# A change to a kernel

A Trainium2 kernel in raw Bass. Each change is traced through the code before it is run; then its result is given, and at the end why.

## The inputs

From the reference program:

~~~python
kernel_name = 'mk_decoder_postln_d1_seqx_r4_8b5b1a'
~~~

The reference program's inputs, by name, type and shape:

~~~text
x: float32 [16, 256, 256]
ctx_768: float32 [16, 256, 192]
L0_attn_mu_k: float32 [256]
L0_attn_mu_v: float32 [256]
L0_attn_mu_r: float32 [256]
L0_attn_Wk: float32 [256, 256]
L0_attn_Wv: float32 [256, 256]
L0_attn_Wr: float32 [256, 256]
L0_attn_W_out: float32 [256, 256]
L0_attn_w: float32 [256]
L0_attn_u: float32 [256]
L0_xattn_Wq: float32 [256, 256]
L0_xattn_bq: float32 [256]
L0_xattn_Wk: float32 [192, 256]
L0_xattn_bk: float32 [256]
L0_xattn_Wv: float32 [192, 256]
L0_xattn_bv: float32 [256]
L0_xattn_Wo: float32 [256, 256]
L0_xattn_bo: float32 [256]
L0_ffn_w_gate: float32 [16, 256]
L0_ffn_w1_e: float32 [16, 128, 256]
L0_ffn_w3_e: float32 [16, 128, 256]
L0_ffn_w2_e: float32 [16, 256, 128]
L0_ffn_w1_s: float32 [256, 256]
L0_ffn_w3_s: float32 [256, 256]
L0_ffn_w2_s: float32 [256, 256]
~~~

## The kernel

This version passes the check below. Parts that the changes do not touch are left out, as marked.

~~~python
from contextlib import ExitStack
import numpy as np
import concourse.bass as bass
from concourse import mybir
F32 = mybir.dt.float32
F32R = mybir.dt.float32r
ACT = mybir.ActivationFunctionType
ALU = mybir.AluOpType
AX = mybir.AxisListType
P = 128
L, TOK, D = 16, 256, 256
CKV = 192
CP = CKV // 2
NT = TOK // P
ND = D // P
HEADS, HD = 16, 16
HG = P // HD
E, F = 16, 128
GROUPS, TOPG, TOPK = 4, 2, 4
EG = E // GROUPS
PAIRS = E // 2 + 1
SCALE = float(HD) ** -0.5
CLAMP = 10000.0
EPS = 1e-5
HB = 32
HT = P // HB
NHT = HEADS // HT
WCH = 384
NWCH = 2 * PAIRS * F // WCH
class Step:
    def __init__(self, i, off):
        self.i, self.off = i, off
        self.l = 2 * i + off
        self.half = i + off // 2
        self.par = off % 2
    def plus(self, k):
        return Step(self.i, self.off + k)
class Event:
    def __init__(self, sem, per):
        self.sem, self.per = sem, per
    def at(self, step, k=None):
        return step.l * self.per + (self.per if k is None else k)
def first(step):
    return isinstance(step.l, int) and step.l == 0
TAIL_AT = [1, 2, 3, 4, 5, 6]
MIX_AT = 4
ROUTER_AT = [6, 7, 8]
ROUTER_SIGNALS = [0, 7, 13, 13]
VECS = ["mu_k", "mu_v", "mu_r", "w", "u", "bq", "bk"]
def decoder_layer(nc, x, xT, ctxT, vecs, rows, wproj, wctx, wo, w1, w3, w2, wg, ident, sel, sel2, parity, below, out):
    with ExitStack() as ctx:
        def sb(name, shape, dt=F32):
            return ctx.enter_context(nc.sbuf_tensor(name, shape, dt))
        def bank(name):
            return ctx.enter_context(nc.psum_tensor(name, [P, 512], F32))
        def sem(name):
            return ctx.enter_context(nc.semaphore(name))
        def event(name, per=1):
            return Event(sem(name), per)
        Wp = sb("Wp", [P, 5, ND, D])
        WK, WV, WR, WOUT, WQ = range(5)
# ... lines 62 to 75 left out
        vec = sb("vec", [P, len(VECS), ND])
# ... lines 77 to 79 left out
        decay = sb("decay", [P, ND])
# ... lines 81 to 85 left out
        xTs = sb("xTs", [P, 2, ND, TOK])
        xs = sb("xs", [P, NT, D])
        cT = sb("cT", [CP, 2, TOK])
        dx = sb("dx", [P, ND, TOK])
        mix = sb("mix", [P, 3, ND, TOK])
        ek = sb("ek", [P, ND, TOK])
        ekv = sb("ekv", [P, ND, TOK])
        thr = sb("thr", [P, ND, TOK])
        den = sb("den", [P, ND, TOK])
        num = sb("num", [P, ND, TOK])
        Sd = sb("Sd", [P, ND, TOK])
        Sn = sb("Sn", [P, ND, TOK])
# ... lines 98 to 100 left out
        QT = sb("QT", [P, 2, ND, TOK])
        KT = sb("KT", [P, 2, ND, TOK])
# ... lines 103 to 108 left out
        PT = sb("PT", [P, 2, NT, TOK])
        rT = sb("rT", [HEADS, TOK])
        ao = sb("ao", [P, NHT, TOK])
        gth = sb("gth", [P, NT * E])
        sc = sb("sc", [P, NT, E])
        pair = sb("pair", [P, NT * GROUPS, 6])
        gsum = sb("gsum", [P, NT, GROUPS])
        ggt = sb("ggt", [P, NT, GROUPS, GROUPS])
        geq = sb("geq", [P, NT, GROUPS, GROUPS])
        grank = sb("grank", [P, NT, GROUPS])
        gok = sb("gok", [P, NT, GROUPS])
        msk = sb("msk", [P, NT, E])
        egt = dx[:, :, :].rearrange("p t (i j) -> p t i j", i=E)
        eeq = den[:, :, :].rearrange("p t (i j) -> p t i j", i=E)
        erank = sb("erank", [P, NT, E])
        wsel = sb("wsel", [P, NT, E])
        wsum = sb("wsum", [P, NT])
        wrec = sb("wrec", [P, NT])
        x2 = sb("x2", [P, 2, NT, D])
        x2T = sb("x2T", [P, 2, 2, ND, TOK], F32R)
        comb = sb("comb", [P, NT, 2, E])
        combh = sb("combh", [2 * E, TOK], F32R)
# ... lines 131 to 139 left out
        def cols(b, n=2):
            return b[:, :].rearrange("p (n c) -> p n c", n=n)
# ... lines 142 to 148 left out
        s_zero = sem("s_zero")
        s_ew = sem("s_ew")
        s_decay = sem("s_decay")
        s_qs = sem("s_qs")
        s_qb = sem("s_qb")
        s_xT = [sem("s_xT0"), sem("s_xT1")]
        s_x = sem("s_x")
        s_ctx = sem("s_ctx")
        s_out = [sem("s_out0"), sem("s_out1")]
        d_dx = event("d_dx")
        d_mix = event("d_mix", 3)
        p_kvr = event("p_kvr", 3)
        a_ek = event("a_ek")
        d_ekv = event("d_ekv")
        a_thr = event("a_thr")
        d_den = event("d_den", 2)
        d_state = event("d_state", 2)
        d_rden = event("d_rden", 2)
        d_num = event("d_num")
        d_wkv = event("d_wkv")
        p_wout = event("p_wout")
        d_z1 = event("d_z1")
        d_x1 = event("d_x1")
        g_x1b = event("g_x1b")
        p_x1T = event("p_x1T")
        a_x1T = event("a_x1T")
# ... lines 175 to 223 left out
        block = ctx.enter_context(nc.Block())
        def last_bodies(body):
            body(Step(L // 2, -1), B=True, T=True, C=True, F=True)
            body(Step(L // 2, 0), T=True, C=True, F=True)
            body(Step(L // 2, 1), C=True, F=True)
            body(Step(L // 2, 2), F=True)
        def bodies(eng, body):
            body(Step(0, -1), A=True)
            body(Step(0, 0), A=True, B=True)
            body(Step(0, 1), A=True, B=True, T=True)
            body(Step(0, 2), A=True, B=True, T=True, C=True)
            with eng.Fori(1, (L - 2) // 2) as i:
                body(Step(i, 1), A=True, B=True, T=True, C=True, F=True)
                body(Step(i, 2), A=True, B=True, T=True, C=True, F=True)
            last_bodies(body)
        @block.sync
        def _(sp):
            def load(step):
                p = step.par
                if not first(step):
                    sp.wait_ge(d_mix.sem, d_mix.at(step.plus(-1)))
                sp.dma_start(xTs[:, p], xT[bass.ds(step.l, 1)].rearrange("a (j p) t -> p (a j) t", p=P)).then_inc(s_xT[p], 16)
                if not first(step):
                    sp.wait_ge(p_v.sem, p_v.at(step.plus(-1)))
                sp.dma_start(cT[:, :, :], ctxT[bass.ds(step.l, 1)].rearrange("a (j p) t -> p (a j) t", p=CP)).then_inc(s_ctx, 16)
                if not first(step):
                    sp.wait_ge(d_z1.sem, d_z1.at(step.plus(-1)))
                sp.dma_start(xs[:, :, :], x[bass.ds(step.l, 1)].rearrange("a (t p) d -> p (a t) d", p=P)).then_inc(s_x, 16)
            sp.dma_start(vec[:, :, :], vecs).then_inc(s_const, 16)
            sp.dma_start(par_mask[:, :], parity).then_inc(s_const, 16)
            load(Step(0, 0))
            sp.dma_start(Wp[:, :, :, :], wproj.rearrange("w (j p) d -> p w j d", p=P)).then_inc(s_att, 16)
            sp.dma_start(Wc[:, :, :, :], wctx.rearrange("w (j p) d -> p w j d", p=CP)).then_inc(s_att, 16)
            sp.dma_start(idn[:, :], ident).then_inc(s_const, 16)
            sp.dma_start(bv_row[:, :], rows[0]).then_inc(s_const, 16)
            sp.dma_start(bo_row[:, :], rows[1]).then_inc(s_const, 16)
            sp.dma_start(selh[:, :, :], sel).then_inc(s_const, 16)
            sp.dma_start(sele_raw[:, :], sel2).then_inc(s_const, 16)
            sp.dma_start(lower[:, :, :], below).then_inc(s_const, 16)
            sp.dma_start(Wg[:, :, :], wg.rearrange("(j p) e -> p j e", p=P)).then_inc(s_const, 16)
            sp.dma_start(Wo[:, :, :], wo.rearrange("c p h -> p c h")).then_inc(s_att, 16)
            def body(s, A=False, B=False, T=False, C=False, F=False):
                a, f = s.plus(1), s.plus(-3)
                if A and not (isinstance(a.l, int) and a.l == L - 1):
                    load(a.plus(1))
                if F:
                    sp.wait_ge(d_yo.sem, d_yo.at(f))
                    sp.dma_start(out[bass.ds(f.l, 1)].rearrange("a (t p) d -> p (a t) d", p=P), yo[:, f.par]).then_inc(s_out[f.par], 16)
            def load_experts(w, src):
                for n in range(w * NWCH, (w + 1) * NWCH):
                    if n >= 2:
                        sp.wait_ge(s_split, n - 1)
                    c = (n - w * NWCH) * WCH
                    sp.dma_start(wraw[:, n % 2], src[:, c:c + WCH].rearrange("(j p) f -> p j f", p=P)).then_inc(s_raw[n % 2], 16)
            body(Step(0, -1), A=True)
            load_experts(0, w1)
            body(Step(0, 0), A=True, B=True)
            load_experts(1, w3)
            sp.dma_start(W2[:, :, :], w2.rearrange("c p h -> p c h")).then_inc(s_w2, 16)
            body(Step(0, 1), A=True, B=True, T=True)
            body(Step(0, 2), A=True, B=True, T=True, C=True)
            with sp.Fori(1, (L - 4) // 2) as i:
                body(Step(i, 1), A=True, B=True, T=True, C=True, F=True)
                body(Step(i, 2), A=True, B=True, T=True, C=True, F=True)
            body(Step((L - 4) // 2, 1), A=True, B=True, T=True, C=True, F=True)
            body(Step((L - 4) // 2, 2), A=True, B=True, T=True, C=True, F=True)
            last_bodies(body)
            for p in range(2):
                sp.wait_ge(s_out[p], 16 * L // 2)
        @block.tensor
        def _(pe):
            mm = pe.matmul
            def proj(dst, w, src, n):
                for m in range(ND):
                    for j in range(n):
                        last = mm(dst[:, m, :], w[:, j, m * P:(m + 1) * P], src[:, j, :], start=(j == 0), stop=(j == n - 1))
                return last
            def token_proj(dst, w, src, n):
                for t in range(NT):
                    for j in range(n):
                        last = mm(dst[:, t, :], src[:, j, t * P:(t + 1) * P], w[:, j, :], start=(j == 0), stop=(j == n - 1))
                return last
            def turn(dst, src):
                for j in range(ND):
                    for t in range(NT):
                        last = pe.transpose(dst[:, j, t * P:(t + 1) * P], src[:, t, j * P:(j + 1) * P], idn[:, :])
                return last
            M = cols(bM)
            def split(dst, w, x, js, start=True, stop=True):
                terms = [(j, a, b) for j in js for a, b in ((0, 0), (0, 1), (1, 0))]
                for n, (j, a, b) in enumerate(terms):
                    last = mm(dst, w(a, j), x(b, j), start=(start and n == 0), stop=(stop and n == len(terms) - 1))
                return last
            def a_chunk(s, n, t, c):
                if n == 0:
                    if first(s):
                        pe.wait_ge(s_att, 48)
                    elif c is not None:
                        pe.wait_ge(d_combT.sem, d_combT.at(c))
                    else:
                        pe.wait_ge(a_q.sem, a_q.at(s.plus(-1)))
                    pe.wait_ge(d_mix.sem, d_mix.at(s, 1))
                    proj(M, Wp[:, WK], mix[:, 0], ND).then_inc(p_kvr.sem, 1)
                elif n == 1:
                    pe.wait_ge(d_mix.sem, d_mix.at(s, 2))
                    pe.wait_ge(a_ek.sem, a_ek.at(s))
                    if t is not None:
                        pe.wait_ge(a_rT.sem, a_rT.at(t))
                    proj(M, Wp[:, WV], mix[:, 1], ND).then_inc(p_kvr.sem, 1)
                elif n == 2:
                    pe.wait_ge(d_mix.sem, d_mix.at(s, 3))
                    pe.wait_ge(d_ekv.sem, d_ekv.at(s))
                    if t is not None:
                        pe.wait_ge(d_ao.sem, d_ao.at(t, 1))
                    proj(M, Wp[:, WR], mix[:, 2], ND).then_inc(p_kvr.sem, 1)
                elif n == 3:
                    pe.wait_ge(s_ctx, 16 * (s.l + 1))
                    pe.wait_ge(a_thr.sem, a_thr.at(s))
                    if t is not None:
                        pe.wait_ge(d_ao.sem, d_ao.at(t, 2))
                    proj(M, Wc[:, 0], cT, 2).then_inc(p_k.sem, 1)
                elif n == 4:
                    pe.wait_ge(a_k.sem, a_k.at(s))
                    if t is not None:
                        pe.wait_ge(d_z2.sem, d_z2.at(t))
                    token_proj(M, Wc[:, 1], cT, 2).then_inc(p_v.sem, 1)
                elif n == 5:
                    pe.wait_ge(d_v.sem, d_v.at(s))
                    if t is not None:
                        pe.wait_ge(d_x2T.sem, d_x2T.at(t))
                    pe.wait_ge(d_wkv.sem, d_wkv.at(s))
                    token_proj(M, Wp[:, WOUT], num, ND).then_inc(p_wout.sem, 1)
                elif n == 6:
                    pe.wait_ge(d_x1.sem, d_x1.at(s))
                    if t is not None:
                        pe.wait_ge(a_gate.sem, a_gate.at(t))
                    turn(M, x1).then_inc(p_x1T.sem, 1)
                elif n == 7:
                    pe.wait_ge(a_x1T.sem, a_x1T.at(s))
                    proj(M, Wp[:, WQ], x1T, ND).then_inc(p_q.sem, 1)
            def t_chunk(s, n, a):
                if n == 0:
                    if a is not None:
                        pe.wait_ge(a_ek.sem, a_ek.at(a))
                    else:
                        pe.wait_ge(d_combT.sem, d_combT.at(s.plus(-1)))
                    pe.wait_ge(d_rr.sem, d_rr.at(s))
                    for t in range(NT):
# ... lines 372 to 402 left out
            def turn_combine(s, a):
                if a is not None:
                    pe.wait_ge(a_q.sem, a_q.at(a))
                else:
                    pe.wait_ge(a_gate.sem, a_gate.at(s))
                pe.wait_ge(d_comb.sem, d_comb.at(s))
                for t in range(NT):
                    last = pe.transpose(bM[0:2 * E, t * P:(t + 1) * P], comb[:, t].rearrange("p a e -> p (a e)"), idn[:, :])
                last.then_inc(p_comb.sem, 1)
            def scores(s, h):
# ... lines 413 to 421 left out
                S = cols(bS)
# ... lines 423 to 425 left out
            def turn_probs(s, h):
                pe.wait_ge(a_exp.sem, a_exp.at(s, h + 1))
                if h:
                    pe.wait_ge(a_pt.sem, a_pt.at(s, h))
                turn(cols(bT), Pr[:, h % 2]).then_inc(p_t.sem, 1)
# ... lines 431 to 443 left out
            def gate(s, k):
                if k == 0:
                    pe.wait_ge(d_x2T.sem, d_x2T.at(s))
                    if not first(s):
                        pe.wait_ge(d_t1.sem, d_t1.at(s.plus(-1)))
                else:
                    pe.wait_ge(d_t1.sem, d_t1.at(s, k))
                for i in range(2):
                    c = (2 * k + i) * F
                    last = split(cols(bG)[:, i, :], lambda a, j: W13[:, 0, a, j, c:c + F], lambda b, j: x2T[:, s.par, b, j, :], range(ND))
                last.then_inc(p_g.sem, 1)
            def up(s, k):
                if k:
                    pe.wait_ge(d_t2.sem, d_t2.at(s, k))
                elif not first(s):
                    pe.wait_ge(d_t2.sem, d_t2.at(s.plus(-1)))
                for i in range(2):
                    c = (2 * k + i) * F
                    last = split(cols(bU)[:, i, :], lambda a, j: W13[:, 1, a, j, c:c + F], lambda b, j: x2T[:, s.par, b, j, :], range(ND))
                last.then_inc(p_u.sem, 1)
            def combine(s, k):
                if k == 1:
                    pe.wait_ge(d_combT.sem, d_combT.at(s))
                    if not first(s):
                        pe.wait_ge(d_t3.sem, d_t3.at(s.plus(-1)))
                else:
                    pe.wait_ge(d_t3.sem, d_t3.at(s, k - 1))
                for i in range(2):
                    e = 2 * (k - 1) + i
                    last = mm(cols(bC)[:, i, :], sele[:, e:e + 1].to_broadcast([2 * E, P]), combT[:, s.par, :], start=True, stop=True)
                last.then_inc(p_c.sem, 1)
            def down(s, k):
                if k == 0:
                    pe.wait_ge(d_t2.sem, d_t2.at(s, 1))
                    if not first(s):
                        pe.wait_ge(d_z3.sem, d_z3.at(s.plus(-1)))
                else:
                    pe.wait_ge(d_t3.sem, d_t3.at(s, k))
                for t in range(NT):
                    for c in range(2):
                        last = mm(cols(bY)[:, t, :], hid[:, k % 2, c, t * P:(t + 1) * P], W2[:, 2 * k + c, :],
                                  start=(k == 0 and t == 0 and c == 0), stop=(k == PAIRS - 1 and c == 1), skip_group_check=True)
                last.then_inc(p_y.sem, 1)
            def body(s, A=False, B=False, T=False, C=False, F=False):
                a, t, c, f = s.plus(1), s.plus(-1), s.plus(-2), s.plus(-3)
                for k in range(PAIRS + 1):
                    h = 2 * k
                    heads = B and h < HEADS
                    if heads:
                        scores(s, h)
                    if C and k < PAIRS:
                        gate(c, k)
                    if B and 0 < h <= HEADS:
                        turn_probs(s, h - 1)
                    if C and k < PAIRS:
                        up(c, k)
                    if C and k == 0:
                        turn_combine(c, s if B else None)
                    if T and k in TAIL_AT:
                        t_chunk(t, TAIL_AT.index(k), a if A else None)
                    if B and 0 < h <= HEADS:
                        values(s, h - 1)
                    if heads:
                        scores(s, h + 1)
                    if C and 0 < k < PAIRS:
                        combine(c, k)
                    if heads:
                        turn_probs(s, h)
                    if C and k:
                        down(c, k - 1)
                    if A and k < 8:
                        a_chunk(a, k, t if T else None, c if C else None)
                    if heads:
                        values(s, h)
# ... lines 518 to 531 left out
        def _(act):
            fn = act.activation
            M = bM[:, :]
            def flat(t):
                return t.rearrange("p a b -> p (a b)")
            act.wait_ge(s_const, 16 * 9)
            fn(ew[:, :], vec[:, 3, :], ACT.Exp).then_inc(s_ew, 1)
            fn(eu[:, :], vec[:, 4, :], ACT.Exp)
            act.wait_ge(s_ew, 1)
            fn(decay[:, :], ew[:, :], ACT.Exp, scale=-1.0).then_inc(s_decay, 1)
            act.wait_ge(s_qb, 1)
            def a_chunk(s, n):
                if n == 0:
                    act.wait_ge(p_kvr.sem, p_kvr.at(s, 1))
                    fn(flat(ek[:, :, :]), M, ACT.Exp).then_inc(a_ek.sem, 1)
                elif n == 2:
                    act.wait_ge(p_kvr.sem, p_kvr.at(s, 3))
                    fn(flat(thr[:, :, :]), M, ACT.Tanh, scale=0.5).then_inc(a_thr.sem, 1)
                elif n == 3:
                    act.wait_ge(p_k.sem, p_k.at(s))
                    for j in range(ND):
                        last = fn(KT[:, s.par, j, :], cols(bM)[:, j, :], ACT.Identity, bias=vec[:, 6, j:j + 1])
                    last.then_inc(a_k.sem, 1)
                elif n == 6:
                    act.wait_ge(p_x1T.sem, p_x1T.at(s))
                    fn(flat(x1T[:, :, :]), M, ACT.Copy).then_inc(a_x1T.sem, 1)
                elif n == 7:
                    act.wait_ge(p_q.sem, p_q.at(s))
                    if not first(s):
                        act.wait_ge(p_s.sem, p_s.at(s.plus(-1)))
                    for hp in range(2):
                        for j in range(ND):
                            last = fn(QT[:, hp, j, :], cols(bM)[:, j, :], ACT.Identity,
                                      bias=qbias[:, hp, j:j + 1], scale=qscale[:, hp:hp + 1])
                    last.then_inc(a_q.sem, 1)
            def exps(s, h):
                act.wait_ge(d_max.sem, d_max.at(s, h + 1))
                if h >= 2:
                    act.wait_ge(p_t.sem, p_t.at(s, h - 1))
                for t in range(NT):
                    last = fn(Pr[:, h % 2, t, :], Sc[:, h % 2, t, :], ACT.Exp, bias=nmx[:, h, t:t + 1], accum_out=rs[:, s.par, t, h:h + 1])
                last.then_inc(a_exp.sem, 1)
            def copy_probs(s, h):
                act.wait_ge(p_t.sem, p_t.at(s, h + 1))
                if h >= 2:
                    act.wait_ge(p_av.sem, p_av.at(s, h - 1))
                fn(flat(PT[:, h % 2]), bT[:, :], ACT.Copy).then_inc(a_pt.sem, 1)
            def copy_out(s, half):
                act.wait_ge(p_av.sem, p_av.at(s, HEADS // 2 * (half + 1)))
                if half == 0 and not first(s):
                    act.wait_ge(p_wo.sem, p_wo.at(s.plus(-1)))
                fn(flat(ao[:, 2 * half:2 * half + 2, :]), bO[:, :], ACT.Copy).then_inc(a_o.sem, 1)
            def t_chunk(s, n):
                if n == 0:
                    act.wait_ge(p_rT.sem, p_rT.at(s))
                    fn(rT[:, :], bM[0:HEADS, 0:TOK], ACT.Copy).then_inc(a_rT.sem, 1)
                elif n == 4:
                    act.wait_ge(p_x2T.sem, p_x2T.at(s))
                    fn(flat(x2T[:, s.par, 0]), M, ACT.Copy).then_inc(a_x2T.sem, 1)
                elif n == 5:
                    act.wait_ge(p_gate.sem, p_gate.at(s))
                    fn(gth[:, :], bM[:, 0:NT * E], ACT.Tanh, scale=0.5).then_inc(a_gate.sem, 1)
            def body(s, A=False, B=False, T=False, C=False, F=False):
                a, t, c, f = s.plus(1), s.plus(-1), s.plus(-2), s.plus(-3)
                for k in range(PAIRS + 1):
                    h = 2 * k
                    heads = B and h < HEADS
                    if C and k < PAIRS:
                        act.wait_ge(p_g.sem, p_g.at(c, k + 1))
                        if k:
                            act.wait_ge(d_t2.sem, d_t2.at(c, k))
                        elif not first(c):
                            act.wait_ge(d_t2.sem, d_t2.at(c.plus(-1)))
                        fn(flat(tg[:, :, :]), bG[:, :], ACT.Tanh, scale=0.5).then_inc(a_tg.sem, 1)
                    if B and 0 < h <= HEADS:
                        copy_probs(s, h - 1)
                    if heads:
                        exps(s, h)
                    if T and k in TAIL_AT:
                        t_chunk(t, TAIL_AT.index(k))
                    if B and h in (HEADS // 2, HEADS):
                        copy_out(s, h // (HEADS // 2) - 1)
                    if C and k == 0:
                        act.wait_ge(p_comb.sem, p_comb.at(c))
                        fn(combh[:, :], bM[0:2 * E, 0:TOK], ACT.Copy).then_inc(a_comb.sem, 1)
                    if heads:
                        copy_probs(s, h)
                        exps(s, h + 1)
                    if A and k < 8:
                        a_chunk(a, k)
            bodies(act, body)
        @block.vector
        def _(dve):
            stt, tt, ts = dve.scalar_tensor_tensor, dve.tensor_tensor, dve.tensor_scalar
            M = cols(bM)
            def flat(t):
                return t.rearrange("p a b -> p (a b)")
            def moments(n, s, src):
                for t in range(NT):
                    last = dve.bn_stats(st[:, n, t, :], src[:, t, :])
                last.then_inc(d_st[n].sem, 1)
                dve.wait_ge(s_zero, 1)
                dve.wait_ge(d_st[n].sem, d_st[n].at(s))
                for t in range(NT):
                    last = dve.bn_aggr(mv[:, n, t, :], st[:, n, t, :])
                last.then_inc(d_mv[n].sem, 1)
                dve.wait_ge(d_mv[n].sem, d_mv[n].at(s))
                ts(vpe[:, n, :], mv[:, n, :, 1], EPS, None, ALU.add).then_inc(d_vpe[n].sem, 1)
            def norm(n, s, src, dst, done):
                dve.wait_ge(g_rstd[n].sem, g_rstd[n].at(s))
                for t in range(NT):
                    last = ts(dst[:, t, :], src[:, t, :], mv[:, n, t, 0:1], rstd[:, n, t:t + 1], ALU.subtract, ALU.mult)
                last.then_inc(done.sem, 1)
# ... lines 645 to 649 left out
            dve.wait_ge(s_const, 16 * 9)
            ts(qscale[:, :], par_mask[:, :], SCALE, None, ALU.mult).then_inc(s_qs, 1)
            dve.wait_ge(s_zero, 1)
            dve.wait_ge(s_qs, 1)
            for hp in range(2):
                last = ts(qbias[:, hp, :], vec[:, 5, :], qscale[:, hp:hp + 1], None, ALU.mult)
            last.then_inc(s_qb, 1)
            dve.tensor_copy(sele[:, :], sele_raw[:, 0:E]).then_inc(s_small, 1)
            ts(minus_low[:, :], sele_raw[:, E:E + 1], -1.0, None, ALU.mult).then_inc(s_small, 1)
            dve.tensor_copy(Wgs[:, 0], Wg[:, :, :]).then_inc(s_small, 1)
            dve.wait_ge(s_small, 3)
            tt(Wgs[:, 1], Wg[:, :, :], Wgs[:, 0].bitcast(F32), ALU.subtract).then_inc(s_small, 1)
            dve.wait_ge(s_decay, 1)
            def mixes(s):
                dve.wait_ge(s_xT[s.par], 16 * (s.half + 1))
                now, before = xTs[:, s.par], xTs[:, 1 - s.par]
                tt(dx[:, :, :], now, before, ALU.subtract).then_inc(d_dx.sem, 1)
                dve.wait_ge(d_dx.sem, d_dx.at(s))
                for m in range(3):
                    for j in range(ND):
                        last = stt(mix[:, m, j, :], dx[:, j, :], vec[:, m, j:j + 1], before[:, j, :], ALU.mult, ALU.add)
                    last.then_inc(d_mix.sem, 1)
            def a_chunk(s, n):
                if n == 1:
                    dve.wait_ge(p_kvr.sem, p_kvr.at(s, 2))
                    dve.wait_ge(a_ek.sem, a_ek.at(s))
                    tt(ekv[:, :, :], ek[:, :, :], M, ALU.mult).then_inc(d_ekv.sem, 1)
                    for j in range(ND):
                        last = stt(den[:, j, :], ek[:, j, :], eu[:, j:j + 1], Sd[:, j, :], ALU.mult, ALU.add)
                    last.then_inc(d_den.sem, 1)
                    dve.wait_ge(d_ekv.sem, d_ekv.at(s))
                    for j in range(ND):
                        last = stt(num[:, j, :], ekv[:, j, :], eu[:, j:j + 1], Sn[:, j, :], ALU.mult, ALU.add)
                    last.then_inc(d_den.sem, 1)
                elif n == 2:
                    dve.wait_ge(d_den.sem, d_den.at(s))
                    for j in range(ND):
                        last = stt(Sd[:, j, :], Sd[:, j, :], decay[:, j:j + 1], ek[:, j, :], ALU.mult, ALU.add)
                    last.then_inc(d_state.sem, 1)
                    for j in range(ND):
                        last = stt(Sn[:, j, :], Sn[:, j, :], decay[:, j:j + 1], ekv[:, j, :], ALU.mult, ALU.add)
                    last.then_inc(d_state.sem, 1)
                elif n == 3:
                    dve.wait_ge(a_thr.sem, a_thr.at(s))
                    dve.reciprocal(den[:, 0, :], den[:, 0, :]).then_inc(d_rden.sem, 1)
                    stt(flat(num[:, :, :]), flat(thr[:, :, :]), 1.0, flat(num[:, :, :]), ALU.add, ALU.mult).then_inc(d_num.sem, 1)
                elif n == 4:
                    dve.wait_ge(p_v.sem, p_v.at(s))
                    for t in range(NT):
                        last = tt(Vs[:, s.par, t, 0:D], bv_row[:, :], M[:, t, :], ALU.add)
                    last.then_inc(d_v.sem, 1)
                    dve.reciprocal(den[:, 1, :], den[:, 1, :]).then_inc(d_rden.sem, 1)
                    dve.wait_ge(d_rden.sem, d_rden.at(s))
                    dve.wait_ge(d_num.sem, d_num.at(s))
                    tt(num[:, :, :], num[:, :, :], den[:, :, :], ALU.mult).then_inc(d_wkv.sem, 1)
                elif n == 5:
                    dve.wait_ge(p_wout.sem, p_wout.at(s))
                    if not first(s):
                        dve.wait_ge(p_x1T.sem, p_x1T.at(s.plus(-1)))
                        dve.wait_ge(g_x1b.sem, g_x1b.at(s.plus(-1)))
                    dve.wait_ge(s_x, 16 * (s.l + 1))
                    stt(x1[:, :, :], M, 0.5, xs[:, :, :], ALU.mult, ALU.add).then_inc(d_z1.sem, 1)
                    dve.wait_ge(d_z1.sem, d_z1.at(s))
                    moments(0, s, x1)
            def clip(s, h):
                dve.wait_ge(p_s.sem, p_s.at(s, h + 1))
                if h >= 2:
                    dve.wait_ge(a_exp.sem, a_exp.at(s, h - 1))
                ts(flat(Sc[:, h % 2]), bS[:, :], CLAMP, -CLAMP, ALU.min, ALU.max).then_inc(d_clip.sem, 1)
                dve.wait_ge(d_clip.sem, d_clip.at(s, h + 1))
                dve.tensor_reduce(nmx[:, h, :], Sc[:, h % 2], AX.X, ALU.max, negate=True).then_inc(d_max.sem, 1)
            def t_chunk(s, n):
                if n == 0:
                    dve.wait_ge(a_exp.sem, a_exp.at(s))
                    dve.reciprocal(flat(rr[:, :, :]), flat(rs[:, s.par])).then_inc(d_rr.sem, 1)
                elif n in (1, 2):
                    dve.wait_ge(p_R.sem, p_R.at(s, n))
                    dve.wait_ge(a_o.sem, a_o.at(s))
                    half = ao[:, 2 * (n - 1):2 * n, :]
                    tt(half, half, M, ALU.mult).then_inc(d_ao.sem, 1)
                elif n == 3:
                    dve.wait_ge(p_wo.sem, p_wo.at(s))
                    dve.wait_ge(g_x1b.sem, g_x1b.at(s))
                    tt(x2[:, s.par], x1b[:, s.par], M, ALU.add).then_inc(d_z2.sem, 1)
                elif n == 4:
                    dve.wait_ge(a_x2T.sem, a_x2T.at(s))
                    tt(x2T[:, s.par, 1], M, x2T[:, s.par, 0].bitcast(F32), ALU.subtract).then_inc(d_x2T.sem, 1)
            def router(s, part):
                step = [ROUTER_SIGNALS[part]]
                def did(ins):
                    step[0] += 1
                    ins.then_inc(d_gate.sem, 1)
                    return step[0]
                def after(k):
                    dve.wait_ge(d_gate.sem, d_gate.at(s, k))
                v = sc[:, :, :].rearrange("p t (g e) -> p (t g) e", e=EG)
                def ranks(val, gt, eq, rank, n):
                    for t in range(NT):
                        vj = val[:, t, :].rearrange("p (a e) -> p a e", a=1).to_broadcast([P, n, n])
                        vi = val[:, t, :].rearrange("p (e a) -> p e a", a=1).to_broadcast([P, n, n])
                        tt(gt[:, t], vj, vi, ALU.is_gt)
                        last = tt(eq[:, t], vj, vi, ALU.is_equal)
                    k = did(last)
                    after(k)
                    for t in range(NT):
                        last = tt(eq[:, t], eq[:, t], lower[:, 0:n, 0:n], ALU.mult)
                    after(did(last))
                    after(did(tt(gt.rearrange("p t i j -> p (t i j)"), gt.rearrange("p t i j -> p (t i j)"),
                                 eq.rearrange("p t i j -> p (t i j)"), ALU.add)))
                    did(dve.tensor_reduce(rank, gt.rearrange("p t i j -> p (t i) j"), AX.X, ALU.add))
                if part == 0:
                    dve.wait_ge(a_gate.sem, a_gate.at(s))
                    after(did(ts(flat(sc[:, :, :]), gth[:, :], 0.5, 0.5, ALU.mult, ALU.add)))
                    for n, (i, j) in enumerate([(0, 1), (0, 2), (0, 3), (1, 2), (1, 3), (2, 3)]):
                        last = tt(pair[:, :, n:n + 1], v[:, :, i:i + 1], v[:, :, j:j + 1], ALU.add)
                    after(did(last))
                    after(did(dve.tensor_reduce(gsum[:, :, :].rearrange("p t g -> p (t g)"), pair[:, :, :], AX.X, ALU.max)))
                    ranks(gsum, ggt[:, :, :, :], geq[:, :, :, :], grank[:, :, :].rearrange("p t g -> p (t g)"), GROUPS)
                elif part == 1:
                    after(step[0])
                    after(did(ts(gok[:, :, :], grank[:, :, :], float(TOPG) - 0.5, 2.0, ALU.is_lt, ALU.mult)))
                    m4 = msk[:, :, :].rearrange("p t (g e) -> p (t g) e", e=EG)
                    g4 = gok[:, :, :].rearrange("p t (g a) -> p (t g) a", a=1).to_broadcast([P, NT * GROUPS, EG])
                    after(did(tt(m4, v, g4, ALU.mult)))
                    ranks(msk, egt, eeq, erank[:, :, :].rearrange("p t e -> p (t e)"), E)
                else:
                    after(step[0])
                    for t in range(NT):
                        last = stt(wsel[:, t, :], erank[:, t, :], float(TOPK) - 0.5, sc[:, t, :], ALU.is_lt, ALU.mult,
                                   accum_out=wsum[:, t:t + 1])
                    last.then_inc(d_wsel.sem, 1)
                    dve.wait_ge(d_wsel.sem, d_wsel.at(s))
                    ts(wrec[:, :], wsum[:, :], 1e-6, None, ALU.add).then_inc(d_wsum.sem, 1)
                    dve.wait_ge(d_wsum.sem, d_wsum.at(s))
                    dve.reciprocal(wrec[:, :], wrec[:, :]).then_inc(d_wrec.sem, 1)
                    dve.wait_ge(d_wrec.sem, d_wrec.at(s))
                    for t in range(NT):
                        for n in range(2):
                            last = ts(comb[:, t, n, :], wsel[:, t, :], wrec[:, t:t + 1], None, ALU.mult)
                    last.then_inc(d_comb.sem, 1)
                assert step[0] == ROUTER_SIGNALS[part + 1], step[0]
            def hidden_gate(s, k):
                dve.wait_ge(a_tg.sem, a_tg.at(s, k + 1))
                t1 = flat(tg[:, :, :])
                stt(t1, t1, 1.0, bG[:, :], ALU.add, ALU.mult).then_inc(d_t1.sem, 1)
            def hidden_up(s, k):
                dve.wait_ge(d_t1.sem, d_t1.at(s, k + 1))
                dve.wait_ge(p_u.sem, p_u.at(s, k + 1))
                if k >= 2:
                    dve.wait_ge(p_y.sem, p_y.at(s, k - 1))
                elif not first(s):
                    dve.wait_ge(p_y.sem, p_y.at(s.plus(-1)))
                tt(flat(hid[:, k % 2]), flat(tg[:, :, :]), bU[:, :], ALU.mult).then_inc(d_t2.sem, 1)
            def hidden_combine(s, k):
                h = flat(hid[:, k % 2])
                dve.wait_ge(p_c.sem, p_c.at(s, k))
                dve.wait_ge(d_t2.sem, d_t2.at(s, k + 1))
                tt(h, h, bC[:, :], ALU.mult).then_inc(d_t3.sem, 1)
            def last_sum(s):
                dve.wait_ge(p_y.sem, p_y.at(s))
                if not (isinstance(s.l, int) and s.l < 2):
                    dve.wait_ge(s_out[s.par], 16 * s.half)
                stt(yo[:, s.par], cols(bY), 0.5, x2[:, s.par], ALU.mult, ALU.add).then_inc(d_z3.sem, 1)
            def body(s, A=False, B=False, T=False, C=False, F=False, mix_next=True):
                a, t, c, f = s.plus(1), s.plus(-1), s.plus(-2), s.plus(-3)
                for k in range(PAIRS + 1):
                    h = 2 * k
                    heads = B and h < HEADS
                    if heads:
                        clip(s, h)
                    if A and k == 6:
                        norm(0, a, x1, x1, d_x1)
                    if T and k == TAIL_AT[3] + 1:
                        norm(1, t, x2[:, t.par], x2[:, t.par], d_x2)
                    if F and k == 2:
                        norm(2, f, yo[:, f.par], yo[:, f.par], d_yo)
                    if C and k < PAIRS:
                        hidden_gate(c, k)
                        hidden_up(c, k)
                    if C and k == 0:
                        dve.wait_ge(a_comb.sem, a_comb.at(c))
                        stt(combT[:, c.par, :], combh[:, :].bitcast(F32), minus_low[:, :], bM[0:2 * E, 0:TOK], ALU.mult, ALU.add).then_inc(d_combT.sem, 1)
                    if T and k == 0:
                        t_chunk(t, 0)
                    if T and k > 1 and k in TAIL_AT:
                        t_chunk(t, TAIL_AT.index(k))
                    if F and k == 0:
                        last_sum(f)
                    if heads:
                        clip(s, h + 1)
                    if C and 0 < k < PAIRS:
                        hidden_combine(c, k)
                    if F and k == 1:
                        dve.wait_ge(d_z3.sem, d_z3.at(f))
                        moments(2, f, yo[:, f.par])
                    if T and k == TAIL_AT[3]:
                        dve.wait_ge(d_z2.sem, d_z2.at(t))
                        moments(1, t, x2[:, t.par])
                    if T and k in ROUTER_AT:
                        router(t, ROUTER_AT.index(k))
                    if A and k < 8:
                        a_chunk(a, k)
                    if A and mix_next and k == MIX_AT:
                        mixes(a.plus(1))
            mixes(Step(0, 0))
            body(Step(0, -1), A=True)
            body(Step(0, 0), A=True, B=True)
            body(Step(0, 1), A=True, B=True, T=True)
            body(Step(0, 2), A=True, B=True, T=True, C=True)
            with dve.Fori(1, (L - 4) // 2) as i:
                body(Step(i, 1), A=True, B=True, T=True, C=True, F=True)
                body(Step(i, 2), A=True, B=True, T=True, C=True, F=True)
            body(Step((L - 4) // 2, 1), A=True, B=True, T=True, C=True, F=True)
            body(Step((L - 4) // 2, 2), A=True, B=True, T=True, C=True, F=True, mix_next=False)
            last_bodies(body)
        @block.gpsimd
        def _(pool):
            def rsqrt(n, s):
                pool.wait_ge(d_vpe[n].sem, d_vpe[n].at(s))
                pool.tensor_tensor(rstd[:, n, :], vpe[:, n, :], mhalf[:, :], ALU.pow).then_inc(g_rstd[n].sem, 1)
            def split_experts(w):
                for n in range(w * NWCH, (w + 1) * NWCH):
                    c = (n - w * NWCH) * WCH
                    pool.wait_ge(s_raw[n % 2], 16 * (n // 2 + 1))
                    pool.tensor_copy(W13[:, w, 0, :, c:c + WCH], wraw[:, n % 2]).then_inc(s_high, 1)
                    pool.wait_ge(s_high, n + 1)
                    pool.tensor_tensor(W13[:, w, 1, :, c:c + WCH], wraw[:, n % 2], W13[:, w, 0, :, c:c + WCH].bitcast(F32),
                                       ALU.subtract).then_inc(s_split, 1)
            def body(s, A=False, B=False, T=False, C=False, F=False):
                a, t, c, f = s.plus(1), s.plus(-1), s.plus(-2), s.plus(-3)
                if F:
                    rsqrt(2, f)
                if T:
                    rsqrt(1, t)
                if A:
                    rsqrt(0, a)
                    pool.wait_ge(d_x1.sem, d_x1.at(a))
                    if T:
                        pool.wait_ge(d_z2.sem, d_z2.at(t))
                    for n in range(NT):
                        last = pool.tensor_tensor(x1b[:, a.par, n, :], x1[:, n, :], bo_row[:, :], ALU.add)
                    last.then_inc(g_x1b.sem, 1)
            pool.wait_ge(s_zero, 1)
            pool.wait_ge(s_const, 16 * 9)
            body(Step(0, -1), A=True)
            split_experts(0)
            body(Step(0, 0), A=True, B=True)
            split_experts(1)
            body(Step(0, 1), A=True, B=True, T=True)
            body(Step(0, 2), A=True, B=True, T=True, C=True)
            with pool.Fori(1, (L - 2) // 2) as i:
                body(Step(i, 1), A=True, B=True, T=True, C=True, F=True)
                body(Step(i, 2), A=True, B=True, T=True, C=True, F=True)
            last_bodies(body)
def kernel(**inputs):
    import concourse.bacc as _bacc
    from concourse.bass_utils import run_bass_kernel_spmd as _run
    a = {k: np.asarray(v) for k, v in inputs.items()}
    at, xa, ff = "L0_attn_", "L0_xattn_", "L0_ffn_"
    def column(v):
        return v.reshape(ND, P).T
    def padded_rows(w):
        w = w.reshape(HEADS, HD, D)
        return np.concatenate([w, np.zeros_like(w)], axis=1).reshape(NHT, P, D)
    p = np.arange(P)
    arrays = {
        "x": a["x"],
        "xT": a["x"].transpose(0, 2, 1),
        "ctxT": a["ctx_768"].transpose(0, 2, 1),
        "vecs": np.stack([column(a[at + "mu_k"]), column(a[at + "mu_v"]), column(a[at + "mu_r"]), column(a[at + "w"]),
                          column(a[at + "u"]), column(a[xa + "bq"]), column(a[xa + "bk"])], axis=1),
        "rows": np.stack([np.broadcast_to(a[xa + "bv"], (P, D)), np.broadcast_to(a[xa + "bo"], (P, D))]),
        "wproj": np.stack([a[at + "Wk"].T, a[at + "Wv"].T, a[at + "Wr"].T, a[at + "W_out"].T, a[xa + "Wq"]]),
        "wctx": np.stack([a[xa + "Wk"], a[xa + "Wv"]]),
        "wo": padded_rows(a[xa + "Wo"]),
        "w1": np.concatenate([a[ff + "w1_s"], a[ff + "w1_e"].reshape(E * F, D)]).T,
        "w3": np.concatenate([a[ff + "w3_s"], a[ff + "w3_e"].reshape(E * F, D)]).T,
        "w2": np.concatenate([a[ff + "w2_s"].T.reshape(2, P, D), a[ff + "w2_e"].transpose(0, 2, 1)]),
        "wg": a[ff + "w_gate"].T,
        "ident": np.eye(P, dtype=np.float32),
        "sel": (np.arange(HEADS)[:, None, None] == HT * np.arange(NHT)[None, :, None] + p[None, None, :] // HB).astype(np.float32),
        "sel2": np.concatenate([np.concatenate([np.eye(E), np.zeros((E, 1))], 1), np.concatenate([np.eye(E), np.ones((E, 1))], 1)]).astype(np.float32),
        "parity": np.stack([p // HD % 2 == 0, p // HD % 2 == 1], axis=1).astype(np.float32),
        "below": np.ascontiguousarray(np.broadcast_to(np.tril(np.ones((E, E), np.float32), -1), (P, E, E))),
    }
    nc = _bacc.Bacc("TRN2", target_bir_lowering=False, num_devices=1)
    args = []
    for name, v in arrays.items():
        arrays[name] = v = np.ascontiguousarray(v)
        args.append(nc.dram_tensor(name, v.shape, mybir.dt.from_np(v.dtype), kind="ExternalInput").ap())
    out = nc.dram_tensor("out", (L, TOK, D), F32, kind="ExternalOutput").ap()
    decoder_layer(nc, *args, out)
    return _run(nc, [arrays], core_ids=[0]).results[0]["out"]
~~~

## The check

Each version is built for the chip and then run in the instruction-level simulator with its race detector on. The run must end, and the outputs must be finite and agree with the reference within bounds. A version can fail by a data race, a semaphore race, a deadlock, NaN or inf, wrong values, a read of memory that it has not written, or a refusal by the build. The simulator fills memory that was never written with NaN and refuses most reads of bytes that still belong to an earlier tile. The race detector takes semaphore waits and drains, with what follows from them, as order. Queue order serves between TensorE's matmuls and transposes, except in the row-tile case below; on another engine it does not order a compute instruction's write after an earlier compute instruction's read, whatever the distance. It also counts as data races, when nothing orders them, two engines on one PSUM bank and 32-partition quadrant, reads included; two matmuls from different row tiles of one tiling mode into one bank and quadrant; and two Pool instructions in which different Q7 cores both read or both write the same 16 partitions, the cores being counted from each operand's start partition. A wait on an engine's compute instruction covers its earlier compute instructions. Most reads of SBUF or PSUM bytes last written under another tensor's name are refused, padding included.

## Change 1, to the kernel above

~~~diff
--- before.py
+++ after.py
@@ -43,7 +43,6 @@
 def first(step):
     return isinstance(step.l, int) and step.l == 0
 TAIL_AT = [1, 2, 3, 4, 5, 6]
-MIX_AT = 4
 ROUTER_AT = [6, 7, 8]
 ROUTER_SIGNALS = [0, 7, 13, 13]
 VECS = ["mu_k", "mu_v", "mu_r", "w", "u", "bq", "bk"]
@@ -118,7 +117,7 @@
         grank = sb("grank", [P, NT, GROUPS])
         gok = sb("gok", [P, NT, GROUPS])
         msk = sb("msk", [P, NT, E])
-        egt = dx[:, :, :].rearrange("p t (i j) -> p t i j", i=E)
+        egt = num[:, :, :].rearrange("p t (i j) -> p t i j", i=E)
         eeq = den[:, :, :].rearrange("p t (i j) -> p t i j", i=E)
         erank = sb("erank", [P, NT, E])
         wsel = sb("wsel", [P, NT, E])
@@ -155,14 +154,15 @@
         s_x = sem("s_x")
         s_ctx = sem("s_ctx")
         s_out = [sem("s_out0"), sem("s_out1")]
-        d_dx = event("d_dx")
-        d_mix = event("d_mix", 3)
+        g_dx = event("g_dx")
+        g_dmix = event("g_dmix", 3)
+        g_mix = event("g_mix", 3)
         p_kvr = event("p_kvr", 3)
         a_ek = event("a_ek")
         d_ekv = event("d_ekv")
         a_thr = event("a_thr")
         d_den = event("d_den", 2)
-        d_state = event("d_state", 2)
+        g_state = event("g_state", 4)
         d_rden = event("d_rden", 2)
         d_num = event("d_num")
         d_wkv = event("d_wkv")
@@ -241,7 +241,7 @@
             def load(step):
                 p = step.par
                 if not first(step):
-                    sp.wait_ge(d_mix.sem, d_mix.at(step.plus(-1)))
+                    sp.wait_ge(g_mix.sem, g_mix.at(step.plus(-1)))
                 sp.dma_start(xTs[:, p], xT[bass.ds(step.l, 1)].rearrange("a (j p) t -> p (a j) t", p=P)).then_inc(s_xT[p], 16)
                 if not first(step):
                     sp.wait_ge(p_v.sem, p_v.at(step.plus(-1)))
@@ -322,16 +322,16 @@
                         pe.wait_ge(d_combT.sem, d_combT.at(c))
                     else:
                         pe.wait_ge(a_q.sem, a_q.at(s.plus(-1)))
-                    pe.wait_ge(d_mix.sem, d_mix.at(s, 1))
+                    pe.wait_ge(g_mix.sem, g_mix.at(s, 1))
                     proj(M, Wp[:, WK], mix[:, 0], ND).then_inc(p_kvr.sem, 1)
                 elif n == 1:
-                    pe.wait_ge(d_mix.sem, d_mix.at(s, 2))
+                    pe.wait_ge(g_mix.sem, g_mix.at(s, 2))
                     pe.wait_ge(a_ek.sem, a_ek.at(s))
                     if t is not None:
                         pe.wait_ge(a_rT.sem, a_rT.at(t))
                     proj(M, Wp[:, WV], mix[:, 1], ND).then_inc(p_kvr.sem, 1)
                 elif n == 2:
-                    pe.wait_ge(d_mix.sem, d_mix.at(s, 3))
+                    pe.wait_ge(g_mix.sem, g_mix.at(s, 3))
                     pe.wait_ge(d_ekv.sem, d_ekv.at(s))
                     if t is not None:
                         pe.wait_ge(d_ao.sem, d_ao.at(t, 1))
@@ -543,6 +543,8 @@
             def a_chunk(s, n):
                 if n == 0:
                     act.wait_ge(p_kvr.sem, p_kvr.at(s, 1))
+                    if not first(s):
+                        act.wait_ge(g_state.sem, g_state.at(s.plus(-1)))
                     fn(flat(ek[:, :, :]), M, ACT.Exp).then_inc(a_ek.sem, 1)
                 elif n == 2:
                     act.wait_ge(p_kvr.sem, p_kvr.at(s, 3))
@@ -660,19 +662,12 @@
             dve.wait_ge(s_small, 3)
             tt(Wgs[:, 1], Wg[:, :, :], Wgs[:, 0].bitcast(F32), ALU.subtract).then_inc(s_small, 1)
             dve.wait_ge(s_decay, 1)
-            def mixes(s):
-                dve.wait_ge(s_xT[s.par], 16 * (s.half + 1))
-                now, before = xTs[:, s.par], xTs[:, 1 - s.par]
-                tt(dx[:, :, :], now, before, ALU.subtract).then_inc(d_dx.sem, 1)
-                dve.wait_ge(d_dx.sem, d_dx.at(s))
-                for m in range(3):
-                    for j in range(ND):
-                        last = stt(mix[:, m, j, :], dx[:, j, :], vec[:, m, j:j + 1], before[:, j, :], ALU.mult, ALU.add)
-                    last.then_inc(d_mix.sem, 1)
             def a_chunk(s, n):
                 if n == 1:
                     dve.wait_ge(p_kvr.sem, p_kvr.at(s, 2))
                     dve.wait_ge(a_ek.sem, a_ek.at(s))
+                    if not first(s):
+                        dve.wait_ge(g_state.sem, g_state.at(s.plus(-1)))
                     tt(ekv[:, :, :], ek[:, :, :], M, ALU.mult).then_inc(d_ekv.sem, 1)
                     for j in range(ND):
                         last = stt(den[:, j, :], ek[:, j, :], eu[:, j:j + 1], Sd[:, j, :], ALU.mult, ALU.add)
@@ -681,16 +676,9 @@
                     for j in range(ND):
                         last = stt(num[:, j, :], ekv[:, j, :], eu[:, j:j + 1], Sn[:, j, :], ALU.mult, ALU.add)
                     last.then_inc(d_den.sem, 1)
-                elif n == 2:
-                    dve.wait_ge(d_den.sem, d_den.at(s))
-                    for j in range(ND):
-                        last = stt(Sd[:, j, :], Sd[:, j, :], decay[:, j:j + 1], ek[:, j, :], ALU.mult, ALU.add)
-                    last.then_inc(d_state.sem, 1)
-                    for j in range(ND):
-                        last = stt(Sn[:, j, :], Sn[:, j, :], decay[:, j:j + 1], ekv[:, j, :], ALU.mult, ALU.add)
-                    last.then_inc(d_state.sem, 1)
                 elif n == 3:
                     dve.wait_ge(a_thr.sem, a_thr.at(s))
+                    dve.wait_ge(d_den.sem, d_den.at(s))
                     dve.reciprocal(den[:, 0, :], den[:, 0, :]).then_inc(d_rden.sem, 1)
                     stt(flat(num[:, :, :]), flat(thr[:, :, :]), 1.0, flat(num[:, :, :]), ALU.add, ALU.mult).then_inc(d_num.sem, 1)
                 elif n == 4:
@@ -810,7 +798,7 @@
                 if not (isinstance(s.l, int) and s.l < 2):
                     dve.wait_ge(s_out[s.par], 16 * s.half)
                 stt(yo[:, s.par], cols(bY), 0.5, x2[:, s.par], ALU.mult, ALU.add).then_inc(d_z3.sem, 1)
-            def body(s, A=False, B=False, T=False, C=False, F=False, mix_next=True):
+            def body(s, A=False, B=False, T=False, C=False, F=False):
                 a, t, c, f = s.plus(1), s.plus(-1), s.plus(-2), s.plus(-3)
                 for k in range(PAIRS + 1):
                     h = 2 * k
@@ -849,19 +837,7 @@
                         router(t, ROUTER_AT.index(k))
                     if A and k < 8:
                         a_chunk(a, k)
-                    if A and mix_next and k == MIX_AT:
-                        mixes(a.plus(1))
-            mixes(Step(0, 0))
-            body(Step(0, -1), A=True)
-            body(Step(0, 0), A=True, B=True)
-            body(Step(0, 1), A=True, B=True, T=True)
-            body(Step(0, 2), A=True, B=True, T=True, C=True)
-            with dve.Fori(1, (L - 4) // 2) as i:
-                body(Step(i, 1), A=True, B=True, T=True, C=True, F=True)
-                body(Step(i, 2), A=True, B=True, T=True, C=True, F=True)
-            body(Step((L - 4) // 2, 1), A=True, B=True, T=True, C=True, F=True)
-            body(Step((L - 4) // 2, 2), A=True, B=True, T=True, C=True, F=True, mix_next=False)
-            last_bodies(body)
+            bodies(dve, body)
         @block.gpsimd
         def _(pool):
             def rsqrt(n, s):
@@ -875,10 +851,32 @@
                     pool.wait_ge(s_high, n + 1)
                     pool.tensor_tensor(W13[:, w, 1, :, c:c + WCH], wraw[:, n % 2], W13[:, w, 0, :, c:c + WCH].bitcast(F32),
                                        ALU.subtract).then_inc(s_split, 1)
-            def body(s, A=False, B=False, T=False, C=False, F=False):
+            def mixes(s):
+                pool.wait_ge(s_xT[s.par], 16 * (s.half + 1))
+                now, before = xTs[:, s.par], xTs[:, 1 - s.par]
+                pool.tensor_tensor(dx[:, :, :], now, before, ALU.subtract).then_inc(g_dx.sem, 1)
+                pool.wait_ge(g_dx.sem, g_dx.at(s))
+                for m in range(3):
+                    if not first(s):
+                        pool.wait_ge(p_kvr.sem, p_kvr.at(s.plus(-1), m + 1))
+                    mu = vec[:, m, :].rearrange("p (j a) -> p j a", a=1).to_broadcast([P, ND, TOK])
+                    pool.tensor_tensor(mix[:, m], dx[:, :, :], mu, ALU.mult).then_inc(g_dmix.sem, 1)
+                    pool.wait_ge(g_dmix.sem, g_dmix.at(s, m + 1))
+                    pool.tensor_tensor(mix[:, m], mix[:, m], before, ALU.add).then_inc(g_mix.sem, 1)
+            def sums(s):
+                pool.wait_ge(d_den.sem, d_den.at(s))
+                by = decay[:, :].rearrange("p (j a) -> p j a", a=1).to_broadcast([P, ND, TOK])
+                pool.tensor_tensor(Sd[:, :, :], Sd[:, :, :], by, ALU.mult).then_inc(g_state.sem, 1)
+                pool.tensor_tensor(Sn[:, :, :], Sn[:, :, :], by, ALU.mult).then_inc(g_state.sem, 1)
+                pool.wait_ge(g_state.sem, g_state.at(s, 2))
+                pool.tensor_tensor(Sd[:, :, :], Sd[:, :, :], ek[:, :, :], ALU.add).then_inc(g_state.sem, 1)
+                pool.tensor_tensor(Sn[:, :, :], Sn[:, :, :], ekv[:, :, :], ALU.add).then_inc(g_state.sem, 1)
+            def body(s, A=False, B=False, T=False, C=False, F=False, mix_next=True):
                 a, t, c, f = s.plus(1), s.plus(-1), s.plus(-2), s.plus(-3)
                 if F:
                     rsqrt(2, f)
+                if A:
+                    sums(a)
                 if T:
                     rsqrt(1, t)
                 if A:
@@ -889,17 +887,23 @@
                     for n in range(NT):
                         last = pool.tensor_tensor(x1b[:, a.par, n, :], x1[:, n, :], bo_row[:, :], ALU.add)
                     last.then_inc(g_x1b.sem, 1)
+                    if mix_next:
+                        mixes(a.plus(1))
             pool.wait_ge(s_zero, 1)
             pool.wait_ge(s_const, 16 * 9)
+            pool.wait_ge(s_decay, 1)
+            mixes(Step(0, 0))
             body(Step(0, -1), A=True)
             split_experts(0)
             body(Step(0, 0), A=True, B=True)
             split_experts(1)
             body(Step(0, 1), A=True, B=True, T=True)
             body(Step(0, 2), A=True, B=True, T=True, C=True)
-            with pool.Fori(1, (L - 2) // 2) as i:
+            with pool.Fori(1, (L - 4) // 2) as i:
                 body(Step(i, 1), A=True, B=True, T=True, C=True, F=True)
                 body(Step(i, 2), A=True, B=True, T=True, C=True, F=True)
+            body(Step((L - 4) // 2, 1), A=True, B=True, T=True, C=True, F=True)
+            body(Step((L - 4) // 2, 2), A=True, B=True, T=True, C=True, F=True, mix_next=False)
             last_bodies(body)
 def kernel(**inputs):
     import concourse.bacc as _bacc
~~~

### Trace

1. Hunks in order.
- `MIX_AT` is removed; `egt` becomes a view of `num` instead of `dx`.
- `d_dx`, `d_mix` and `d_state` go; `g_dx`, `g_dmix` (3), `g_mix` (3) and `g_state` (4) come.
- SP `load` and PE `a_chunk` 0 to 2 wait on `g_mix`.
- ACT chunk 0 waits on `g_state` of the previous step before writing `ek`.
- DVE loses `mixes` and chunk 2. Chunk 1 gains a `g_state` wait and chunk 3 a `d_den` wait. Its loop becomes `bodies(dve, body)`.
- Pool gains `mixes`, `sums`, a wait on `s_decay` and a split loop tail.

2. Alias `egt` on `num`: shape `[P, 2, 16, 16]` from `[P, 2, 256]`, F32 as before. Could the router overwrite `num` while TensorE still reads it? Router part 1 runs at k=7. At k=5 of the same body chunk 5 did `dve.wait_ge(p_wout.sem, p_wout.at(s))`, and p_wout is signalled by `token_proj(M, Wp[:, WOUT], num, ND)`. That matmul waited on `d_wkv`, so the DVE's own `num` and `den` work is also behind it. In `last_bodies` no A runs, and p_wout of step 15 was awaited in the body before. Closed.

3. The other side of the alias: chunk 1 of the next body writes `num` at k=1. The last `egt` read is the `tensor_reduce` into `erank`, signal 13. Part 2 at k=8 opens with `after(step[0])`, step[0]=13. The write follows that wait. `eeq` on `den` is covered by the same signal. In the body s=1, the first with T, the order is identical.

4. Pool `mixes` at step 0: `s_xT[0]` at 16, `before = xTs[:, 1]`. Who writes slot 1 before that read? Nothing printed loads it before `load(Step(0,1))`, which waits `g_mix.at(0)`=3. The zeroing belongs to left-out setup lines, signalled through `s_zero`. The old DVE code read the same bytes behind `dve.wait_ge(s_zero, 1)`, and Pool now waits `s_zero` at 1 as well, so the same signal orders it. `vec` arrives under `s_const`: SP issues nine DMAs on it (vec, par_mask, idn, bv_row, bo_row, selh, sele_raw, lower, Wg), 144 in total, which is awaited. `Sd` and `Sn` stand the same way as slot 1.

5. Hazards inside `mixes`, step 5: `dx` is written, g_dx waits for 6. Product m=0 waits p_kvr.at(4,1)=13, so TensorE has finished with old `mix[:, 0]`. g_dmix.at(5,1)=16 stands between product and in-place add. m=1 and 2 use 14, 17 and 15, 18. Next step's `dx` write comes after the wait on g_dmix 18, which covers all three reads of `dx`. The next `mix` write comes after p_kvr, itself after `g_mix`. No write rests on queue order alone.

6. `xTs` reuse: load of step 6 into slot 0 waits g_mix.at(5)=18, the third add, whose `before` is slot 0. The `dx` subtraction is earlier on the same engine and was awaited. Ordered.

7. `sums`, step 0: d_den at 2 covers both DVE reads of `Sd` and `Sn`, and transitively `a_ek` and `d_ekv`. The two products bring g_state to 2; the wait is `at(s, 2)`=2; the two adds bring it to 4. Step 7: waits 30, finishes 32. Could the intermediate wait be met by an add? The adds are issued only after it, so only the products can meet it. The next step's products wait on d_den, signalled by DVE after `g_state.at(s-1)`; hence the previous adds have landed.

8. Readers and overwriters of these buffers: ACT overwrites `ek` after g_state.at(s-1), all four increments, which also implies the DVE reads of `ek`. DVE overwrites `ekv` and reads `Sd`, `Sn` after the same count. `decay` is behind `s_decay` on Pool. Good on every trip.

9. Removed chunk 2 took `dve.wait_ge(d_den...)` with it. Does `reciprocal(den[:, 0, :])` or the `num` update run before its producer? Chunk 3 now carries that wait ahead of both. Closed by that line.

10. Q7 cores: the Trainium skill says core k serves its own 16 partitions and that consecutive Pool instructions are no barrier between cores. Every new operand starts at partition 0, spans 128, and each dependent pair has a wait besides. Operands are SBUF F32; Pool touches no PSUM here. The broadcasts are `[P, 2, 256]` with a zero inner step, partition dim intact. Add, subtract and mult are ordinary elementwise ops.

11. Deadlock question: Pool is now a serial chain: rsqrt(2,f), sums(a), rsqrt(1,t), rsqrt(0,a), x1b, mixes(a+1). The DVE produces in order k=1 moments(2), then chunk 1 `d_den`, k=4 moments(1), k=5 moments(0), k=6 `d_x1`. Norms are needed at k=2, 5 and 6. The order matches. mixes(a+1) needs p_kvr(a) from k≤2, and its xT DMA is issued by SP ahead of the `p_v` and `d_z1` waits.

12. Startup: mixes(1) ends Pool's first body before `split_experts(0)`. SP's load(1) waits g_mix(0)=3, p_v(0), d_z1(0), none of which needs the split. Then load_experts(0) feeds Pool. sums(1) follows the split, while ACT needs it only for step 2. mixes(2) precedes `split_experts(1)` likewise. No cycle.

13. Trip counts: Pool `Fori(1, 6)` plus Step(6,1) and Step(6,2) equals the DVE's `Fori(1, 7)`. Step(6,1) has a=14 and mixes(15). Step(6,2) has a=15 and `mix_next=False`, matching SP's skip at L-1. Sixteen mixes, sixteen sums.

14. One semaphore is added net and no SBUF. Parts of scores, t_chunk and values are left out; the printed uses of the old events are all renamed. The riskiest new access is Pool's in-place update of `Sd`/`Sn` reading `ek`/`ekv` across engines, closed by `act.wait_ge(g_state.sem, g_state.at(s.plus(-1)))` and the same wait in DVE chunk 1. Arithmetic is unchanged but for rounding. The forecast is a pass.

Verdict before the run: it passes the check (chance of passing: 88 in 100).

### Result

The version passed the check.

## Why change 1 passed

A near version failed with a data race:

~~~text
RaceCondition: Single-core race (core 0)
READ(den) without proper synchronization with prior op WRITE(den) which is DVE instruction #14, but this READ is only synchronized with DVE instructions through #13.
Prior Instruction I-5137 : DVE TensorScalarPtr out=[dt.float32@den_set:[[512, 128], [1, 256]]] in=[dt.float32@ek_set:[[512, 128], [1, 256]], dt.float32@eu_set:[[2, 128], [1, 1]], dt.float32@Sd_set:[[512, 128], [1, 256]]] op0=AluOpType.mult reverse0=False op1=AluOpType.add reverse1=False apply_transpose=False is_tensor_scalar_addr=False is_scalar_tensor_tensor=True is_tensor_tensor_scan=False negate_second_output=False 
[cut]
~~~

From that version to this one:

~~~diff
--- before.py
+++ after.py
@@ -544,4 +544,6 @@
                 if n == 0:
                     act.wait_ge(p_kvr.sem, p_kvr.at(s, 1))
+                    if not first(s):
+                        act.wait_ge(g_state.sem, g_state.at(s.plus(-1)))
                     fn(flat(ek[:, :, :]), M, ACT.Exp).then_inc(a_ek.sem, 1)
                 elif n == 2:
@@ -665,7 +667,7 @@
                     dve.wait_ge(p_kvr.sem, p_kvr.at(s, 2))
                     dve.wait_ge(a_ek.sem, a_ek.at(s))
-                    tt(ekv[:, :, :], ek[:, :, :], M, ALU.mult).then_inc(d_ekv.sem, 1)
                     if not first(s):
                         dve.wait_ge(g_state.sem, g_state.at(s.plus(-1)))
+                    tt(ekv[:, :, :], ek[:, :, :], M, ALU.mult).then_inc(d_ekv.sem, 1)
                     for j in range(ND):
                         last = stt(den[:, j, :], ek[:, j, :], eu[:, j:j + 1], Sd[:, j, :], ALU.mult, ALU.add)
@@ -677,4 +679,5 @@
                 elif n == 3:
                     dve.wait_ge(a_thr.sem, a_thr.at(s))
+                    dve.wait_ge(d_den.sem, d_den.at(s))
                     dve.reciprocal(den[:, 0, :], den[:, 0, :]).then_inc(d_rden.sem, 1)
                     stt(flat(num[:, :, :]), flat(thr[:, :, :]), 1.0, flat(num[:, :, :]), ALU.add, ALU.mult).then_inc(d_num.sem, 1)
~~~

Moving the state sums to Pool removed DVE chunk 2, and with it a wait that also served chunk 3. In the starting kernel `dve.wait_ge(d_den.sem, d_den.at(s))` stood in chunk 2, ahead of `dve.reciprocal(den[:, 0, :], den[:, 0, :])`. Pool's new `sums` holds a `d_den` wait of its own, but that orders Pool, not DVE.

This version repeats the wait in chunk 3, before the reciprocal and before the in-place `num` update.

The near version lacks that line. Its two other differences, the `g_state` wait in ACT chunk 0 and the place of the `ekv` product, do not touch `den`: the writes of `ek` and `ekv` already follow Pool's earlier `sums` through `g_mix` and `p_kvr`. The message gives the write as I-5137, the `den` update from `ek`, `eu` and `Sd`, DVE #14, with the read ordered only through #13. The reader is cut off; likely it is chunk 3's reciprocal of `den[:, 0, :]`. #13 is likely the `ekv` product, which stands just before and which DVE awaits through `d_ekv`.

The deciding rule is the check's: waits and drains give order. The Trainium skill's VectorE page agrees that the DRAIN does not make a same-engine read-after-write safe. It also reports that one intervening DVE op removed the stale read in its measurements, and several stand between here, so harm from the near version on a chip is unclear (not run).

The trace in hindsight. The forecast was right. Step 9 decided it: it asked what left with chunk 2, and chunk 3's `d_den` wait is the line whose absence the near run reports. Steps 7 and 8 closed the Pool sums, with 30 and 32 correct for step 7.

The recounts agree: 144 for `s_const`; 13, 16 and 18 in `mixes` of step 5; sixteen mixes and sixteen sums; one semaphore net.

Step 4 rested on left-out setup lines for the zeroing of slot 1, `Sd` and `Sn`; the pass settles that for the simulator, and also the deadlock doubts of steps 11 and 12. Step 14 named the state update as the riskiest access, while the near run failed first on `den`.

To carry over. When a block moves from one engine to another, list the waits that leave with it, and check which later instructions on the old engine relied on them for their own read-after-write.
